# A change to a kernel

A Trainium2 kernel in Tile for eight cores. Each change is traced through the code before it is run; then its result is given, and at the end why.

## The reference

~~~python
import numpy as np
import jax
import jax.numpy as jnp
def _softmax(x, axis=-1):
    return jax.nn.softmax(x, axis=axis)
def _gelu(x):
    return jax.nn.gelu(x, approximate=True)
def _silu(x):
    return jax.nn.silu(x)
def _sigmoid(x):
    return jax.nn.sigmoid(x)
def _layernorm(x, axis=-1, eps=1e-05):
    m = jnp.mean(x, axis=axis, keepdims=True)
    v = jnp.var(x, axis=axis, keepdims=True)
    return (x - m) / jnp.sqrt(v + eps)
def _scatter_add(tgt, idx, src, axis=0):
    return tgt.at[idx].add(src)
def _segment_sum(src, seg, n):
    return jax.ops.segment_sum(src, seg, n)
kernel_name = 'mk_cond_resid_d2_seqx_r2_79a8fd'
def setup_float32(seed: int=0):
    np.random.seed(seed)
    _w = jnp.asarray
    def _rec_inputs():
        import jax
        import jax.numpy as jnp
        _rk = jax.random.key(0)
        x = -0.000125 + 0.9999 * jax.random.normal(jax.random.fold_in(_rk, 1), (32, 512, 512), jnp.float32)
        _lenS = 512 - jax.random.randint(jax.random.fold_in(_rk, 7), (32,), 0, max(1, 512 // 4) + 1, jnp.int32)
        _lenS2 = 512 - jax.random.randint(jax.random.fold_in(_rk, 8), (32,), 0, max(1, 512 // 4) + 1, jnp.int32)
        cond_1024 = 0.00513981 + 1.0024 * jax.random.normal(jax.random.fold_in(_rk, 11), (32, 512), jnp.float32)
        return (x, cond_1024)
    x, cond_1024 = _rec_inputs()
    def _L0_cond_setup():
        import jax, jax.numpy as jnp
        import numpy as np
        IN_FEATURES = 512
        OUT_FEATURES = 512
        BATCH = 32
        SEQ = 512
        EPS = 1e-08
        key = jax.random.key(0)
        k1, k2, k3 = jax.random.split(key, 3)
        Efou = jax.random.normal(k1, (BATCH, SEQ, IN_FEATURES), dtype=jnp.float32)
        y = jax.random.normal(k2, (BATCH, IN_FEATURES), dtype=jnp.float32)
        weight = jax.random.normal(k3, (IN_FEATURES, OUT_FEATURES), dtype=jnp.float32)
        return {'Efou': Efou, 'y': y, 'weight': weight}
    _L0_cond_all = _L0_cond_setup()
    _L0_cond_in = {k: v for k, v in _L0_cond_all.items() if k in ('weight',)}
    del _L0_cond_all
    def _L1_cond_setup():
        import jax, jax.numpy as jnp
        import numpy as np
        import math
        N, T, D, H = (128, 256, 512, 512)
        key = jax.random.key(0)
        k1, k2, k3, k4 = jax.random.split(key, 4)
        x = jax.random.normal(k1, (N, T, D), dtype=jnp.float32)
        h0 = jax.random.normal(k2, (N, H), dtype=jnp.float32)
        Wx = jax.random.normal(k3, (D, H), dtype=jnp.float32) / math.sqrt(D)
        Wh = jax.random.normal(k4, (H, H), dtype=jnp.float32) / math.sqrt(H)
        b = jnp.zeros((H,), dtype=jnp.float32)
        return {'x': x, 'h0': h0, 'Wx': Wx, 'Wh': Wh, 'b': b}
    _L1_cond_all = _L1_cond_setup()
    _L1_cond_in = {k: v for k, v in _L1_cond_all.items() if k in ('Wx', 'Wh', 'b')}
    del _L1_cond_all
    return {'x': x, 'cond_1024': cond_1024, 'L0_cond_weight': _L0_cond_in['weight'], 'L1_cond_Wx': _L1_cond_in['Wx'], 'L1_cond_Wh': _L1_cond_in['Wh'], 'L1_cond_b': _L1_cond_in['b']}
def reference_float32(x, cond_1024, L0_cond_weight, L1_cond_Wx, L1_cond_Wh, L1_cond_b):
    import jax
    import jax.numpy as jnp
    def _L0_cond_ref(Efou, y, weight):
        import jax, jax.numpy as jnp
        import numpy as np
        IN_FEATURES = 512
        OUT_FEATURES = 512
        BATCH = 32
        SEQ = 512
        EPS = 1e-08
        scale = 1.0 / np.sqrt(np.float32(weight.shape[0]))
        ys = y * scale
        d = jax.lax.rsqrt(jnp.einsum('bi,io->bo', ys * ys, weight * weight) + EPS)
        out = jnp.einsum('bsi,io->bso', Efou * ys[:, None, :], weight) * d[:, None, :]
        return out
    def _L1_cond_ref(x, h0, Wx, Wh, b):
        import jax, jax.numpy as jnp
        import numpy as np
        import math
        N, T, D, H = (128, 256, 512, 512)
        xw = jnp.einsum('ntd,dh->nth', x, Wx) + b
        def step(h_prev, xw_t):
            h_next = jnp.tanh(xw_t + h_prev @ Wh)
            return (h_next, h_next)
        _, hs = jax.lax.scan(step, h0, jnp.swapaxes(xw, 0, 1))
        return jnp.swapaxes(hs, 0, 1)
    x = x + _L0_cond_ref(x, cond_1024, L0_cond_weight)
    x = x + _L1_cond_ref(x, cond_1024, L1_cond_Wx, L1_cond_Wh, L1_cond_b)
    return x
_drawn_inputs = setup_float32
def setup_float32(seed=0):
    import zlib
    import numpy as np
    out = dict(_drawn_inputs(seed))
    spreads = {'L1_cond_b': (0.0, 0.1)}
    factors = {}
    for name, (base, spread) in spreads.items():
        noise = np.random.default_rng([zlib.crc32(name.encode()), seed]).standard_normal(out[name].shape)
        drawn = base * np.exp(spread * noise) if base else spread * noise
        out[name] = jnp.asarray(drawn.astype(out[name].dtype))
    for name, factor in factors.items():
        out[name] = (out[name] * factor).astype(out[name].dtype)
    return out
def setup_inputs():
    return {k: jnp.asarray(v).astype(jnp.bfloat16) for k, v in setup_float32(0).items()}
def reference(**inputs):
    out = reference_float32(**{k: v.astype(jnp.float32) for k, v in inputs.items()})
    return jax.tree.map(lambda v: v.astype(jnp.bfloat16), out)
~~~

## The kernel

This version passes the check below.

~~~python
from collections import deque
from contextlib import ExitStack
from concourse import bass, mybir
from concourse.masks import make_identity
from concourse.replica_groups import get_cc_xor_peer_info
BF = mybir.dt.bfloat16
F32 = mybir.dt.float32
ACT = mybir.ActivationFunctionType
OP = mybir.AluOpType
ENG = mybir.EngineType
D = 512
KT = 4
NB = 4
S = 512
C = 12
J = 3
L = 43
M = 16
N0 = 2 * M
N = J * M
OFF = N - N0
WARM = 14
T0 = L - WARM
V = WARM + L
G = 4
NBLK = S * NB // 128
RING = 24 * N
LATE = 12
TOL = 2.0**-7
def input_shard_spec():
    return {
        "x": (("core_a", "core_b", "hbm"), None, None),
        "cond_1024": (("core_a", "core_b", "hbm"), None),
    }
def kernel(tc, ins, outs):
    nc = tc.nc
    x, cond = ins["x"], ins["cond_1024"]
    w_in, wx_in, wh_in, b_in = (
        ins["L0_cond_weight"],
        ins["L1_cond_Wx"],
        ins["L1_cond_Wh"],
        ins["L1_cond_b"],
    )
    out = outs[0]
    es = ExitStack()
    const = es.enter_context(tc.tile_pool(name="const", bufs=1))
    xtp = es.enter_context(tc.tile_pool(name="xtp", bufs=4))
    hp = es.enter_context(tc.tile_pool(name="hp", bufs=3))
    ps_t = es.enter_context(tc.tile_pool(name="ps_t", bufs=2, space=bass.MemoryType.PSUM))
    ps_d = es.enter_context(tc.tile_pool(name="ps_d", bufs=2, space=bass.MemoryType.PSUM))
    ps_z = es.enter_context(tc.tile_pool(name="ps_z", bufs=2, space=bass.MemoryType.PSUM))
    def width(t):
        return N0 if t == 0 else N
    def col(t):
        return 0 if t == 0 else N0 + N * (t - 1)
    def pieces(a, b):
        for t in range(L):
            lo, hi = max(col(t), a), min(col(t) + width(t), b)
            if lo < hi:
                yield t, lo, (t == 0) + (lo - col(t)) // M, (hi - lo) // M
    A0 = col(T0)
    A1 = A0 + (96 if A0 % 128 == 96 else 128)
    BA, BZ = A1 // 128, A0 // 128
    ranges = [(A0, A1), (A1, 128 * BA + 128)]
    ranges += [(128 * i, 128 * i + 128) for i in list(range(BA + 1, NBLK)) + list(range(BZ))]
    ranges += [(128 * BZ, A0)]
    recv = const.tile([128, 8, NBLK, D], BF, name="recv")
    xv = x[:, :, :].rearrange("b s d -> (b s) d").rearrange("(m s) d -> m s d", m=M)
    x_first = const.tile([A1 - A0, D], BF, name="x_first")
    def x_rows(a, b):
        if a == A0:
            return x_first[: b - a, :]
        return recv[a % 128 : a % 128 + b - a, 0, a // 128, :]
    def load_x(engs, a, b):
        for eng, (t, at, j, n) in zip(engs, pieces(a, b)):
            first = L * j - 1 + t
            eng.dma_start(
                out=x_first[at - a : at - a + M * n, :]
                if a == A0
                else recv[at % 128 : at % 128 + M * n, 0, at // 128, :],
                in_=xv[:, first : first + L * (n - 1) + 1 : L, :].rearrange("m j d -> j m d"),
            )
    def load_w(eng, t, src, k0, k1):
        eng.dma_start(
            out=t[:, k0:k1, :], in_=src[128 * k0 : 128 * k1, :].rearrange("(k p) o -> p k o", p=128)
        )
    y_sb = const.tile([NB, D], BF, name="y_sb")
    w_sb = const.tile([128, KT, D], BF, name="w_sb")
    wx_sb = const.tile([128, KT, D], BF, name="wx_sb")
    wh_sb = const.tile([128, KT, D], BF, name="wh_sb")
    bT = const.tile([128, KT], BF, name="bT")
    sp = [nc.sync] * 4
    nc.scalar.dma_start(out=y_sb[:], in_=cond[:, :])
    load_w(nc.sync, w_sb, w_in, 0, 2)
    load_w(nc.sync, w_sb, w_in, 2, 4)
    load_x([nc.scalar] + sp, *ranges[0])
    nc.gpsimd.dma_start(out=bT[:], in_=b_in[:].rearrange("(k p) -> p k", p=128))
    load_x(sp, *ranges[1])
    load_x(sp, *ranges[2])
    load_x(sp, *ranges[3])
    load_w(nc.sync, wh_sb, wh_in, 0, 4)
    for span in ranges[4:]:
        load_x(sp, *span)
    ident = const.tile([128, 128], BF, name="ident")
    make_identity(nc, ident[:])
    def new_z():
        return [ps_z.tile([128, G, 2, 64], F32, name=f"z{f}", tag=f"z{f}") for f in range(2)]
    junk = const.tile([128, 512], BF, name="junk")
    nc.vector.memset(junk[:], 0.0)
    warm_in = const.tile([128, 1], F32, name="warm_in")
    nc.vector.memset(warm_in[:], 1.0)
    def fill(bank, n, cols=512):
        for i in range(n):
            nc.tensor.matmul(
                bank[:].rearrange("p s o n -> p (s o n)")[:, :cols],
                lhsT=junk[:, :128],
                rhs=junk[:, :cols],
                start=True,
                stop=True,
            )
    manual = tc.manual_schedule(engines={ENG.PE, ENG.Activation, ENG.DVE})
    manual.__enter__()
    banks = [bank for _ in range(2) for bank in new_z()]
    for bank, n in zip(banks, (1, 1, 1, 2)):
        fill(bank, n)
    warm_act = const.tile([128, 1], F32, name="warm_act")
    nc.scalar.activation(warm_act[:], warm_in[:], ACT.Sqrt)
    load_w(nc.scalar, wx_sb, wx_in, 0, 4)
    w2 = const.tile([128, KT, D], BF, name="w2")
    yT_ps = ps_t.tile([128, KT, NB], BF, name="yT_ps", tag="tr")
    yT = const.tile([128, KT, NB], F32, name="yT")
    y2T = const.tile([128, KT, NB], BF, name="y2T")
    d_ps = ps_d.tile([128, KT, NB], F32, name="d_ps", tag="dm")
    dT = const.tile([128, KT, NB], F32, name="dT")
    dR = const.tile([128, KT, NB], F32, name="dR")
    yx = const.tile([128, KT, 128], BF, name="yx")
    dx = const.tile([128, KT, M], F32, name="dx")
    def spread(dst, src):
        nc.vector.tensor_copy(
            dst[:, :, :M].rearrange("p k (b m) -> p k b m", b=NB),
            src[:].unsqueeze(3).to_broadcast([128, KT, NB, M // NB]),
        )
    for k in range(KT):
        nc.tensor.transpose(yT_ps[:, k, :], y_sb[:, 128 * k : 128 * k + 128], ident[:NB, :NB])
    fill(banks[2], 1)
    fill(banks[3], 2)
    nc.vector.tensor_mul(w2[:, 0], w_sb[:, 0], w_sb[:, 0])
    nc.scalar.square(w2[:, 1], w_sb[:, 1])
    nc.vector.tensor_copy(yT[:], yT_ps[:])
    nc.vector.tensor_mul(y2T[:], yT[:], yT[:])
    nc.vector.tensor_mul(w2[:, 2], w_sb[:, 2], w_sb[:, 2])
    nc.scalar.square(w2[:, 3], w_sb[:, 3])
    spread(yx, yT)
    nc.vector.tensor_copy(
        yx[:, :, M:].rearrange("p k (i m) -> p k i m", m=M),
        yx[:, :, :M].unsqueeze(2).to_broadcast([128, KT, 128 // M - 1, M]),
    )
    end = const.tile([128, KT, N], BF, name="end")
    head = const.tile([128, KT, N], BF, name="head")
    ring = const.tile([128, KT, RING], BF, name="ring")
    def spans(ap):
        return ap.rearrange("p k (b m) -> p k b m", b=NB)
    nc.vector.tensor_copy(spans(head[:, :, :M])[:, :, :, 0], yT[:])
    def in_ring(t):
        at = (col(t) + OFF) % RING
        return ring[:, :, at : at + width(t)]
    x_tiles = {}
    copies = deque()
    def t_unit(a, b):
        n = b - a
        xT, xs = (xtp.tile([128, KT, 128], BF, name=name)[:, :, :n] for name in ("xT", "xs"))
        x_tiles[a] = xT, xs
        tr = ps_t.tile([128, KT, 128], BF, name="tr", tag="tr")[:, :, :n]
        at = 0 if a == A0 else a % 128
        for k in range(KT):
            nc.tensor.transpose(
                tr[:, k, :],
                x_rows(a, b)[:, 128 * k : 128 * k + 128],
                ident[at : at + n, at : at + n],
            )
        nc.vector.tensor_mul(xs, tr, yx[:, :, :n])
        copies.append((xT, tr))
    def copy_x(copy):
        while copies:
            copy(*copies.popleft())
    x1T = const.tile([128, KT, S * NB], BF, name="x1T")
    pending = []
    def d_unit(a, b, i):
        n = b - a
        xT, xs = x_tiles[a]
        oo = slice(2 * i, 2 * i + 2)
        bank = ps_d.tile([128, 2, 128], F32, name="dm", tag="dm")[:, :, :n]
        for o in range(2):
            for k in range(KT):
                nc.tensor.matmul(
                    bank[:, o],
                    lhsT=w_sb[:, k, 128 * (2 * i + o) : 128 * (2 * i + o) + 128],
                    rhs=xs[:, k],
                    start=(k == 0),
                    stop=(k == KT - 1),
                )
        md = xtp.tile([128, 2, 128], F32, name="md", tag="md")[:, :, :n]
        nc.vector.tensor_mul(
            md.rearrange("p o (i m) -> p o i m", m=M),
            bank.rearrange("p o (i m) -> p o i m", m=M),
            dx[:, oo].unsqueeze(2).to_broadcast([128, 2, n // M, M]),
        )
        if pending:
            pending.pop()()
        eng = nc.gpsimd if a == A0 else nc.vector
        pending.append(lambda: eng.tensor_add(x1T[:, oo, a:b], md, xT[:, oo]))
        if i == 1:
            pending.pop()()
    xwT = const.tile([128, 2, WARM, 2, N], F32, name="xwT")
    zs = {}
    def chunk_step(v):
        return v + T0 if v < WARM else v - WARM
    def seed(g, f, first, z=None):
        if f == 0:
            zs[g] = z or new_z()
        z = zs[g][f]
        lo, hi = G * g, min(G * g + G, V)
        fresh = min(max(V - WARM, lo), hi)
        if fresh > lo:
            nc.scalar.copy(
                z[:, : fresh - lo, :, :N],
                bT[:, 2 * f : 2 * f + 2]
                .unsqueeze(1)
                .unsqueeze(3)
                .to_broadcast([128, fresh - lo, 2, N]),
            )
        if hi > fresh:
            nc.scalar.copy(
                z[:, fresh - lo : hi - lo, :, :N],
                xwT[:, f, fresh - L : hi - L],
            )
    def x_unit(vs, f):
        v = vs[0]
        z = zs[v // G][f][:, v % G : v % G + len(vs)]
        steps = [chunk_step(u) for u in vs]
        runs = [(0, steps)] if steps[0] > 0 else [(i, [t]) for i, t in enumerate(steps)]
        for i, ts in runs:
            n, at = width(ts[0]), col(ts[0])
            for o in range(2):
                for k in range(KT):
                    nc.tensor.matmul(
                        z[:, i : i + len(ts), o, :n],
                        lhsT=wx_sb[:, k, 128 * (2 * f + o) : 128 * (2 * f + o) + 128],
                        rhs=x1T[:, k, at : at + len(ts) * n].rearrange("p (s n) -> p s n", n=n),
                        start=False,
                        stop=(k == KT - 1),
                        skip_group_check=True,
                    )
        if v < WARM:
            copy = nc.vector.tensor_copy if f == 0 else nc.scalar.copy
            copy(xwT[:, f, v : v + len(vs)], z[:, :, :, :N])
    def x_pairs(lo):
        return [
            [v for v in (j, j + 1) if v < V - WARM] for j in range(lo, V - WARM, 2)
        ]
    work = []
    todo = deque(ranges)
    ready = 0
    for vs in x_pairs(0):
        v = vs[0]
        while ready < sum(width(chunk_step(u)) for u in range(vs[-1] + 1)):
            a, b = todo.popleft()
            ready += b - a
            n = (b - a) / 128
            r = ranges.index((a, b))
            due = (-8, -4.9, -4.8)[r] if r < 3 else v - (6 if v > 30 else 8)
            work.append((due, -99, 0.27 * n, lambda a=a, b=b: t_unit(a, b), 1))
            for i in range(2):
                due = (-6, -4.5, -2)[r] + i if r < 3 else v - (4 if v > 30 else 6) + i
                work.append((due, -99, 0.53 * n, lambda a=a, b=b, i=i: d_unit(a, b, i), 1))
        for f in range(2):
            early = (v // G - 1) * G + 1 + f
            due = (-4 + f, 1)[v // 2] if v < 4 else max(v - (2 if v > 30 else 3) + f * (v % G == 0), early)
            place = 0 if v < WARM and v % G else 2
            work.append((due, early, 0.39, lambda vs=vs, f=f: x_unit(vs, f), place))
    work.sort(key=lambda unit: (unit[0], unit[4]))
    work = deque(work)
    def run(v, late=None):
        done = 0
        share = sum(unit[2] for unit in work) / max(V - WARM - 1 - v, 1)
        while work:
            i = next((i for i, unit in enumerate(work) if unit[1] <= v), None)
            if i is None or (work[0][0] > v and done + work[i][2] / 2 > share):
                break
            i = 0 if work[0][0] <= v else i
            done += work[i][2]
            unit = work[i]
            del work[i]
            unit[3]()
            if late and done > 0.5:
                late()
                late = None
        if late:
            late()
    warm_h = None
    def step(v):
        nonlocal warm_h
        t = chunk_step(v)
        n = N if v < WARM else width(t)
        if v < WARM:
            prev = warm_h
            warm_h = end if v == WARM - 1 else hp.tile([128, KT, N], BF, name="h", tag="h")
            dst = warm_h[:]
        else:
            prev = (end[:, :, :N0], head)[t] if t < 2 else in_ring(t - 1)
            dst = head[:, :, OFF:] if t == 0 else in_ring(t)
        z = zs[v // G]
        if prev is not None:
            for f in range(2):
                for k in range(KT):
                    for o in range(2):
                        nc.tensor.matmul(
                            z[f][:, v % G, o, :n],
                            lhsT=wh_sb[:, k, 256 * f + 128 * o : 256 * f + 128 * o + 128],
                            rhs=prev[:, k],
                            start=False,
                            stop=(k == KT - 1),
                            skip_group_check=True,
                        )
        for f in range(2):
            nc.scalar.activation(
                dst[:, 2 * f : 2 * f + 2, :], z[f][:, v % G, :, :n], ACT.Tanh
            )
    def add_h(blk):
        sm = hp.tile([128, KT, 128], BF, name="sm", tag="sm")
        at = 0
        while at < 128:
            r = (128 * blk + OFF + at) % RING
            n = min(128 - at, RING - r)
            nc.vector.tensor_add(
                sm[:, :, at : at + n],
                ring[:, :, r : r + n],
                x1T[:, :, 128 * blk + at : 128 * blk + at + n],
            )
            at += n
        return sm
    def put_rows(blk, sm):
        po = ps_t.tile([128, D], BF, name="po", tag="tr")
        for k in range(KT):
            nc.tensor.transpose(po[:, 128 * k : 128 * k + 128], sm[:, k, :], ident[:])
        nc.vector.tensor_copy(recv[:, 0, blk, :], po[:])
    df = xtp.tile([128, KT, N], F32, name="df", tag="df", bufs=1)
    def sweeps(first):
        late = None
        v0 = 0 if first else WARM
        pairs = deque(x_pairs(WARM))
        def add_x(g):
            while pairs and pairs[0][0] // G <= g:
                vs = pairs.popleft()
                for f in range(2):
                    x_unit(vs, f)
        if not first:
            for f in range(2):
                seed(v0 // G, f, first)
            add_x(v0 // G)
        seeds = []
        for v in range(v0, V):
            step(v)
            copy_x(nc.scalar.copy)
            if (v % G == 0 or v == v0) and (v // G + 1) * G < V:
                seeds = [0, 1]
            if seeds:
                seed(v // G + 1, seeds.pop(0), first)
                if seeds and not first:
                    seed(v // G + 1, seeds.pop(0), first)
                if not first:
                    add_x(v // G + 1)
            if first:
                run(v, late)
            elif late:
                late()
            late = None
            t = chunk_step(v)
            if v >= WARM:
                if t == 0:
                    nc.vector.tensor_copy(
                        spans(head[:, :, :M])[:, :, :, 1:],
                        spans(end[:, :, N - M :])[:, :, :, : M // NB - 1],
                    )
                    nc.vector.tensor_copy(in_ring(t), head[:, :, OFF:])
                if (col(t) + width(t)) // 128 > col(t) // 128:
                    blk = (col(t) + width(t)) // 128 - 1
                    sm = add_h(blk)
                    late = lambda blk=blk, sm=sm: put_rows(blk, sm)
        late()
        if first:
            nc.vector.tensor_sub(df[:], in_ring(L - 1), end[:])
        else:
            nc.vector.tensor_copy(end[:], in_ring(L - 1))
    for o in range(KT):
        for k in range(KT):
            nc.tensor.matmul(
                d_ps[:, o, :],
                lhsT=w2[:, k, 128 * o : 128 * o + 128],
                rhs=y2T[:, k, :],
                start=(k == 0),
                stop=(k == KT - 1),
            )
    nc.vector.tensor_scalar(dT[:], d_ps[:], 1.0 / D, 1e-8, OP.mult, OP.add)
    nc.scalar.activation(dT[:], dT[:], ACT.Sqrt, scale=float(D))
    nc.scalar.activation(warm_act[:], dT[:, 0, :1], ACT.Tanh)
    z_first = new_z()
    for f in range(2):
        seed(0, f, True, z_first)
    work.popleft()
    t_unit(A0, A1)
    copy_x(nc.vector.tensor_copy)
    nc.vector.reciprocal(dR[:], dT[:])
    spread(dx, dR)
    fill(banks[2], 1)
    while work[0][0] < 0:
        if work[0][0] == -4.9:
            fill(banks[2], 1)
        work.popleft()[3]()
        if work[0][0] > -5:
            copy_x(nc.scalar.copy)
    sweeps(True)
    manual.__exit__(None, None, None)
    worst = const.tile([128, 1], F32, name="worst")
    good = const.tile([128, 1], BF, name="good")
    ones = const.tile([128, 1], BF, name="ones")
    nc.vector.memset(ones[:], 1.0)
    nc.vector.tensor_reduce(
        worst[:],
        df[:].rearrange("p k n -> p (k n)"),
        mybir.AxisListType.X,
        OP.max,
        apply_absolute_value=True,
    )
    nc.vector.tensor_scalar(good[:], worst[:], TOL, None, OP.is_le)
    cnt_ps = ps_t.tile([1, 1], F32, name="cnt", tag="tr")
    nc.tensor.matmul(cnt_ps[:], lhsT=good[:], rhs=ones[:], start=True, stop=True)
    cnt = const.tile([1, 1], F32, name="cnt")
    cnts = const.tile([1, 8, 1], F32, name="cnts")
    nc.vector.tensor_copy(cnt[:], cnt_ps[:])
    ov = out[:, :, :].rearrange("b s d -> (b s) d").rearrange(
        "(r m s) d -> r m s d", r=8, m=M
    )
    def gather(cc):
        for arm in tc.SwitchCoreId([ENG.Pool, ENG.SP, ENG.Activation], n=128):
            rank = arm.logical % 8
            if rank == 0:
                cc.wait_entry_barrier(synchronizes=[recv[:, 1:]])
                tot = 0
                for peer in range(1, 8):
                    info = get_cc_xor_peer_info(arm.logical + peer, peer)
                    tot += bin(info.peer_dma_mask).count("1")
                for blk in range(NBLK):
                    cc.wait_inc(cc.sems[blk], tot, acquire=[recv[:, 1:, blk, :]])
                    for t, at, j, n in pieces(128 * blk, 128 * blk + 128):
                        for i in range(n):
                            p = at % 128 + M * i
                            other = nc.gpsimd if blk < LATE else nc.scalar
                            eng = other if p // M % 2 else nc.sync
                            eng.dma_start(
                                out=ov[:, :, L * (j + i) - 1 + t, :].rearrange("r m d -> m r d"),
                                in_=recv[p : p + M, :, blk, :],
                            )
            else:
                info = get_cc_xor_peer_info(arm.logical, rank)
                for blk in range(NBLK):
                    cc.remote_dma(
                        recv[:, rank, blk, :],
                        recv[:, 0, blk, :],
                        remote_sem=cc.sems[blk],
                        pid=info.peer_pid,
                        routing_id=info.peer_routing_id,
                        dma_engine_mask=info.peer_dma_mask,
                    )
    with tc.collective(
        replica_groups=[list(range(8))],
        shared_outs=[recv[:, 1:], cnts[:]],
        sems=NBLK + 1,
    ) as cc:
        gather(cc)
        flag_sem = cc.sems[NBLK]
        cc.remote_dma_broadcast_einops(
            cnts[:], cnt[:], remote_sem=flag_sem, repeat="R p f -> S p R f"
        )
        cc.wait_inc(flag_sem, 16, acquire=[cnts[:]])
    total = const.tile([1, 1], F32, name="total")
    nc.vector.reduce_sum(total[:], cnts[:].rearrange("p r f -> p (r f)"), axis=mybir.AxisListType.X)
    passed = const.tile([1, 1], mybir.dt.int32, name="passed")
    nc.vector.tensor_scalar(passed[:], total[:], 1024.0, None, OP.is_equal)
    ok = nc.values_load(passed[:1, :1], min_val=0, max_val=1)
    with tc.If(ok == 0):
        with tc.For_i(0, C):
            sweeps(False)
        with tc.collective(
            replica_groups=[list(range(8))], shared_outs=[recv[:, 1:]], sems=NBLK
        ) as cc2:
            gather(cc2)
    es.close()
~~~

## The check

Each version is built for the chip and then run in the instruction-level simulator with its race detector on. The run must end, and the outputs must be finite and agree with the reference within bounds. A version can fail by a data race, a semaphore race, a deadlock, NaN or inf, wrong values, a read of memory that it has not written, or a refusal by the build. The simulator fills memory that was never written with NaN and refuses most reads of bytes that still belong to an earlier tile. Tile gives a tile its slot at its first write; tiles of one tag take their slots in the order in which the code first writes them, while other ready work may be reordered; a deadlock over slots is found when the kernel is built.

## Change 1, to the kernel above

~~~diff
--- before.py
+++ after.py
@@ -275,7 +275,7 @@
                 work.append((due, -99, 0.53 * n, lambda a=a, b=b, i=i: d_unit(a, b, i), 1))
         for f in range(2):
             early = (v // G - 1) * G + 1 + f
-            due = (-4 + f, 1)[v // 2] if v < 4 else max(v - (2 if v > 30 else 3) + f * (v % G == 0), early)
+            due = (-4 + f, 1)[v // 2] if v < 4 else max(v - (1 if v > 30 else 3) + f * (v % G == 0), early)
             place = 0 if v < WARM and v % G else 2
             work.append((due, early, 0.39, lambda vs=vs, f=f: x_unit(vs, f), place))
     work.sort(key=lambda unit: (unit[0], unit[4]))
~~~

### Trace

1. The diff has one hunk, one line in the `work` builder. For pairs with `v > 30`, the due time of `x_unit(vs, f)` moves from `v - 2` to `v - 1`, plus `f * (v % G == 0)`. It touches the order of matmuls into `z0`/`z1` (PSUM, `ps_z`) on the PE queue. No shape, tag or semaphore name changes.

2. Affected pairs start at v = 32, 34, 36, 38, 40 and 42. New dues (f=0, f=1) are 32: 31, 32; 34: 33, 33; 36: 35, 36; 38: 37, 37; 40: 39, 40; 42: 41, 41. The `early` values (29/30, 33/34, 37/38 by group) are all lower, so `max` leaves the dues alone.

3. When must a unit be issued? `sweeps` calls `step(v)`, then the seeds, then `run(v, late)`. `step(v)` issues the `wh_sb` matmuls and then `nc.scalar.activation(dst..., z[f][:, v % G, :, :n], ACT.Tanh)`. The `wx_sb` product for v must therefore be issued by `run(v-1)`. Units 32 f1, 36 f1 and 40 f1 now have due = v, so nothing forces them before their own step. The old dues were 31, 35 and 39, which was in time.

4. Could pacing still pull them early? `run` breaks when `work[0][0] > v and done + work[i][2] / 2 > share`, with share = remaining / (42 - v). The queue has to be stepped. A0 = 1376, A1 = 1472, giving 17 ranges. At `run(0)` the remainder is 42 x-units (16.38), r3's two d-units (1.06), r4 to r15 (12 × 1.33) and r16 (0.9975), 34.40 in all. The share is 0.819.

5. First trips: v=0 forces r3 d0 and r4 t (0.80); the next x-unit would give 0.995 > 0.819, so the loop breaks. v=1 forces 1.70, leaving 31.90. v=4 does 0.53; the next d-unit gives 0.795 > 0.774. Middle: entering v=20 the remainder is 15.18, share 0.690; one d-unit runs and 0.795 breaks. On every trip up to here forced work alone is done and nothing runs ahead.

6. Near the change: entering v=29 the remainder is 8.5975, share 0.661; r13 d1 runs, the next stops at 0.795. v=30: 8.0675/12 = 0.672; r14 d0 runs, then stop. v=31: 7.5375/11 = 0.685; r14 d1 (0.53) and x32 f0 (0.39) are forced, done = 0.92. The head is then r15 t with due 32 > 31, and 0.92 + 0.135 > 0.685, so it breaks. x32 f1 is still queued.

7. `step(32)` then runs Tanh on `z[1][:, 0]` holding only the `bT` seed and the `Wh` product. `run(32)` adds the Wx product afterwards, where no later reader uses slot 0. So t = chunk_step(32) = 18 has wrong h in features 256 to 511.

8. The others: at v=35 (4.445/7 = 0.635) r15 d1 and x36 f0 are forced, 0.92, and it breaks; x36 f1 runs in `run(36)`, after `step(36)` (t=22). At v=38 the remainder is 1.56, share 0.39, so x40 f0 runs; at v=39 (1.17/3) x40 f1 runs by pace. Pair 40 is in time, and 34, 38 and 42 are as well.

9. Does the late write race or block? Tile tracks the access, so the matmul waits for the Tanh read. Group 9's `z1` is first seeded at v=33, after x32 f1, and the group 8 `z1` tile is still live. The Wx matmul with `start=False` lands in live memory. There is no hazard, NaN or deadlock.

10. Could the fallback mend it? `df` compares `in_ring(L - 1)` with `end`, both at t=42. The errors at t=18 and t=22 have 24 and 20 steps of tanh recurrence to fade, more than the 14 warm-up steps that the design trusts from no state at all. The flag should still count 1024, so `tc.If(ok == 0)`, whose `sweeps(False)` would recompute correctly, is skipped. The test data cannot be evaluated on paper; this is the one residual doubt.

11. Forecast: the run ends cleanly, and finite outputs are wrong at t=18 and t=22 of the chunks and just after, since tanh arguments lack an order-one term over half the features. The omission is certain from issue order; only a taken fallback would hide it.

Verdict before the run: it gives wrong values (chance of passing: 4 in 100).

### Result

The version gave wrong values.

~~~text
AssertionError: relative error 8.106724e-02 > 2e-2
assert 0.08106723507711855 < 0.02
~~~

## Trying a fix

Trace step 7 (with step 8 for v = 36) already found it: `x_unit` for f=1 follows its own Tanh, giving relative error 8.106724e-02 against 2e-2. `v - 1` leaves no room for the added `f * (v % G == 0)`, so the repair caps the sum at `v - 1`.

~~~diff
--- before.py
+++ after.py
@@ -276,5 +276,5 @@
         for f in range(2):
             early = (v // G - 1) * G + 1 + f
-            due = (-4 + f, 1)[v // 2] if v < 4 else max(v - (1 if v > 30 else 3) + f * (v % G == 0), early)
+            due = (-4 + f, 1)[v // 2] if v < 4 else max(min(v - (1 if v > 30 else 3) + f * (v % G == 0), v - 1), early)
             place = 0 if v < WARM and v % G else 2
             work.append((due, early, 0.39, lambda vs=vs, f=f: x_unit(vs, f), place))
~~~

Units 32, 36 and 40 with f=1 become due at 31, 35 and 39, so `run(v - 1)` forces every product before `step(v)`. Both `early` values stay at or below `v - 2`, so `max` cannot undo the cap. Seeds and `d_unit` calls still come earlier, and pairs up to 30 keep their dues. No tile or semaphore is added. The remaining risk is a second fault in the later issue order, which looks small. Chance of passing: 95 in 100.

The patched version passed the check.

The pass confirms that `x_unit` issued no later than `run(v - 1)` cures the fault; the patched version was not run on a chip. The cap keeps the later dues of the f=0 units and of pairs 34, 38 and 42. It gives up the one-step stagger between f=0 and f=1 in pairs 32, 36 and 40, whose f=1 dues return to 31, 35 and 39. No other place needs mending.

## Why change 1 failed

The rule comes from the code's issue order: under `manual_schedule`, an accumulation into a `z` slot must be issued before the Tanh that reads the slot. A due time of at most `v - 1` guarantees this; a later one is in time only if the pacing happens to pull the unit forward, as it did for the f=1 unit of pair 40. Before the change, the base `v - 2` left exactly the one step that `f * (v % G == 0)` adds. A chip would be harmed too, since the wrong order is fixed in the instruction stream (not run).

The trace in hindsight. Steps 3, 6 and 7 hold and decided it: nothing forces or paces the f=1 unit of pair 32 ahead of `step(32)`. A recount agrees with 7.5375 left at v=31, 4.445 at v=35 and 1.56 at v=38, with pair 40 pulled in by pace. Step 10's doubt, whether `tc.If(ok == 0)` would recompute the answer, is settled as far as the outputs go: they stayed wrong, so the fallback was likely skipped. The pass of the patched version bears out that the due times were the fault.

To carry over. When a change moves a deadline in a hand-ordered work queue, check that each unit is forced in the last call before its consumer is issued, and run the pacing sums to see whether anything pulls it earlier. A late accumulation here gives no race or NaN, only a missing term.
